# Attention with layer norms, then a top-1 routed expert feed-forward layer

A Trainium2 kernel in raw Bass, and a series of changes to it. Each change is traced through the code, then its result is given.

The kernel runs five engine queues, ordered by hand-placed semaphores. A pipeline over groups of 512 tokens normalizes rows, forms keys and queries as high and low float32r parts, computes scores in `ps_s`, transposes probabilities through `ps_t`, mixes values in `ps_u`, and routes each token to one expert. In one step the engines work on different groups at once: `g` for scores, `p` for mixing, `r` for routing, `u` for queries and `k` for normalization. The Pool engine scatters finished rows into an expert-sorted DRAM table, counted on `rows_out`. When both counts are complete, sync loads the expert indices (`experts_known`), and a second loop over 128-row blocks applies the chosen expert and scatters the results.

## The inputs

The reference program's inputs, by name, type and shape:

~~~text
L0_attn_x: float32 [4, 1024, 128]
L0_attn_Wq: float32 [128, 128]
L0_attn_Wk: float32 [128, 128]
L0_attn_Wv: float32 [128, 128]
L0_ffn_w_router: float32 [128, 8]
L0_ffn_b_router: float32 [8]
L0_ffn_w1: float32 [8, 128, 256]
L0_ffn_b1: float32 [8, 256]
L0_ffn_w2: float32 [8, 256, 128]
L0_ffn_b2: float32 [8, 128]
~~~

## The kernel

This version passes the check below. Parts that the changes do not touch are left out, as marked.

~~~python
from contextlib import ExitStack
import concourse.bass as bass
from concourse import mybir
F32 = mybir.dt.float32
F32R = mybir.dt.float32r
BF16 = mybir.dt.bfloat16
I32 = mybir.dt.int32
ACT = mybir.ActivationFunctionType
ALU = mybir.AluOpType
AX = mybir.AxisListType
P = 128
EPS = 1e-5
ROUTE_STEPS = 20
WARM_START, WARM_NORM, WARM_SPLIT, WARM_TABLE = 12, 18, 10, 48
def build_layer(nc, x, Wq, Wk, Wv, w_router, b_router, w1, b1, w2, b2, out):
    B, N, D = x.shape
    E, _, H = w1.shape
    T = 4
    G = T * P
    GROUPS = B * N // G
    PER_BATCH = N // G
    KC = N // P
    HC = H // P
    NORM = float(D) ** -0.5
    BLOCKS = (B * N - E) // P + E
    ROW = 2 * D + 4
    C_PROB, C_TOKEN, C_EXPERT = 2 * D, 2 * D + 1, 2 * D + 2
    NO_TOKEN = 1 << 20
    RING = 8
    BLOCKS_PEELED = 2 * RING - 1
# ... lines 31 to 35 left out
    table = nc.dram_tensor("expert_rows", (BLOCKS * P, ROW), F32, kind="Internal").ap()
    table_blocks = table.rearrange("(n p) c -> n p c", p=P)
    with ExitStack() as ctx:
        def sb(name, shape, dt=F32):
            return ctx.enter_context(nc.sbuf_tensor(name, shape, dt))
        def sem(name):
            return ctx.enter_context(nc.semaphore(name))
# ... lines 43 to 63 left out
        br_rep = sb("br_rep", [P, E])
        ident = sb("ident", [P, P])
        before_f = sb("before_f", [P, P])
        before = sb("before", [P, P], BF16)
        ones = sb("ones", [P, P], BF16)
        descend = sb("descend", [P, E])
        steps128 = sb("steps128", [P, T, E])
        tokens = sb("tokens", [P, GROUPS * T], I32)
        experts_of = sb("experts_of", [1, BLOCKS], I32)
        pad_rows = sb("pad_rows", [P, ROW])
        row_sum = sb("row_sum", [P, 2, T])
        weight = sb("weight", [P, 2, T])
        neg_max = sb("neg_max", [P, 2, T])
        stats1 = sb("stats1", [P, 2, T, 6])
        mv1 = sb("mv1", [P, 2, T, 2])
        rstd1 = sb("rstd1", [P, 2, T])
        shift1 = sb("shift1", [P, 2, T])
        stats2 = sb("stats2", [P, T, 6])
        mv2 = sb("mv2", [P, T, 2])
        minus_half = sb("minus_half", [P, T])
        rstd2 = sb("rstd2", [P, T])
        shift2 = sb("shift2", [P, T])
        logit = sb("logit", [P, T, E])
        logit_max = sb("logit_max", [P, T])
        below = sb("below", [P, T, E])
        rank_key = sb("rank_key", [P, T, E])
# ... lines 90 to 107 left out
        def probs_tile(parity, j):
            at = (parity * T + j) * N
            return probs[:, at:at + N]
        at = [0]
        def carve(n):
            at[0] += n
            return probs[:, at[0] - n:at[0]]
# ... lines 115 to 121 left out
        ps_s = [ctx.enter_context(nc.psum_tensor(f"ps_s{n}", [P, N], F32)) for n in range(2)]
        ps_t = [ctx.enter_context(nc.psum_tensor(f"ps_t{n}", [P, G], F32)) for n in range(2)]
        ps_u = ctx.enter_context(nc.psum_tensor("ps_u", [P, G], F32))
        ps_m = ctx.enter_context(nc.psum_tensor("ps_m", [P, G], F32))
# ... lines 126 to 160 left out
        ln2 = sem("ln2")
        scale2 = sem("scale2")
        xn2_ready = sem("xn2_ready")
        xn2T_psum = sem("xn2T_psum")
        xn2T_ready = sem("xn2T_ready")
        logit_psum = sem("logit_psum")
        pick = sem("pick")
        exps_ready = sem("exps_ready")
        prob_ready = sem("prob_ready")
        chosen_ready = sem("chosen_ready")
        counts_psum = sem("counts_psum")
        counts_ready = sem("counts_ready")
        numbered = sem("numbered")
        route = sem("route")
        last_scatters = sem("last_scatters")
        rows_out = [sem(f"rows_out{n}") for n in range(2)]
        experts_known = sem("experts_known")
        b_in = [sem(f"b_in{n}") for n in range(RING)]
        b_x_psum = sem("b_x_psum")
        b_xT = sem("b_xT")
        b_token = sem("b_token")
        b_up = sem("b_up")
        b_hidden = sem("b_hidden")
        b_t_psum = sem("b_t_psum")
# ... lines 185 to 189 left out
        def wait(eng, s, value):
            if not isinstance(value, int) or value > 0:
                eng.wait_ge(s, value)
        def apart(eng):
            eng.sem_inc(passed, 1)
        def parts(s, b):
            found = [2 * b + s + d for d in (0, -1, -2, 2, 1)]
            found = [v if not isinstance(v, int) or 0 <= v < GROUPS else None for v in found]
            return found
        def ps_att(r):
            return ps_s[0] if is_last(r) else ps_m
        def is_first(g):
            return isinstance(g, int) and g == 0
        def is_last(r):
            return isinstance(r, int) and r == GROUPS - 1
        LAST = GROUPS + 2
        LOOP_FROM, LOOP_TO = 1, (GROUPS - 2) // 2
        def pipeline(eng, step):
            for i in range(2 * LOOP_FROM):
                step(i % 2, i // 2)
            with eng.Fori(LOOP_FROM, LOOP_TO) as b:
                for s in range(2):
                    step(s, b)
            for i in range(2 * LOOP_TO, LAST):
                step(i % 2, i // 2)
        LN1_STEPS = 2 * T
        LN2_STEPS = 2 * T
        POSITION_STEP = 16
        PICK_STEPS = 6
        CONSTS = 4 + E + T + 1 + 3 + 1
# ... lines 220 to 223 left out
        def number(a, n):
            return a + RING * n
        def uses(a, n):
            return a // RING + n
        def experts_from(engine, at, count):
            cells = experts_of[0:1, bass.ds(at, count)]
            return nc.values_load_multi_w_load_instructions(
                cells, engines=[engine], min_val=0, max_val=E - 1,
                skip_runtime_bounds_check_because="each is an index among E experts, or a padding row's 0")[1]
        def blocks(eng, step, engine=None):
            def rounds(first, last, n):
                at = max(first - 3, 0)
                known = engine and experts_from(engine, number(at, n), last - at)
                for a in range(first, last):
                    step(a, n, known and [known[max(a - d, 0) - at] for d in (3, 2, 1, 0)])
            rounds(0, RING, 0)
            rounds(RING, BLOCKS_PEELED, 0)
            with eng.Fori(0, (BLOCKS - BLOCKS_PEELED) // RING) as n:
                rounds(BLOCKS_PEELED, BLOCKS_PEELED + RING, n)
        block = ctx.enter_context(nc.Block())
        @block.sync
        def _(sp):
            sp.dma_start(x_all[:, 0:T, :], x_tiles[:, 0:T, :]).then_inc(x_in[0], 16)
            sp.dma_start(wq_sb[:, :], Wq).then_inc(qk_in, 16)
            sp.dma_start(wk_sb[:, :], Wk).then_inc(qk_in, 16)
            sp.dma_start(x_all[:, T:2 * T, :], x_tiles[:, T:2 * T, :]).then_inc(x_in[1], 16)
            sp.dma_start(wv_sb[:, :], Wv).then_inc(v_in, 16)
            sp.dma_start(wr_sb[:, :], w_router).then_inc(router_in, 16)
            sp.dma_start(br_rep[:, :], b_router.partition_broadcast(P)).then_inc(router_in, 16)
            sp.dma_start(x_all[:, 2 * T:, :], x_tiles[:, 2 * T:, :]).then_inc(x_in[2], 16)
            def load_values(b):
                for h in range(2):
                    sp.wait_ge(xn_ready, T * (2 * b + h + 1))
                    apart(sp)
                    wait(sp, mixed, KC * (2 * b - 1) + T * h + T)
                    apart(sp)
                    sp.dma_start(values[:, T * h:T * h + T, :], xn[:, h, :, :]).then_inc(values_in[h], 16)
            load_values(0)
            sp.dma_start(w1_sb[:, :, :], w1.rearrange("e d h -> d e h")).then_inc(experts_in, 16)
            for c in range(HC):
                sp.dma_start(w2_sb[:, :, c, :], w2[:, c * P:(c + 1) * P, :].rearrange("e p d -> p e d"))\
                  .then_inc(experts_in, 16)
            sp.dma_start(b1_rep[:, :, :], b1.partition_broadcast(P)).then_inc(experts_in, 16)
            sp.dma_start(b2_rep[:, :, :], b2.partition_broadcast(P)).then_inc(experts_in, 16)
            with sp.Fori(1, B) as b:
                load_values(b)
            for n in range(2):
                sp.wait_ge(rows_out[n], 16 + 16 * T * GROUPS // 2)
            sp.wait_ge(pT_psum, KC * GROUPS)
            first_rows = table_blocks[:, 0, C_EXPERT:C_EXPERT + 1].rearrange("n c -> c n")
            sp.dma_start(experts_of[0:1, :], first_rows.bitcast(I32),
                         allow_slow_non_contiguous=True).then_inc(experts_known, 16)
            def load_block(a, n, _):
                free = number(a, n) + 1 - RING
                wait(sp, b_done, free)
                apart(sp)
                wait(sp, b_token, free)
                apart(sp)
                rows = table_blocks[bass.ds(number(a, n), 1), :, :].rearrange("n p c -> p (n c)")
                sp.dma_start(block_in[a % RING], rows).then_inc(b_in[a % RING], 16)
            blocks(sp, load_block)
            for n in range(RING):
                sp.wait_ge(b_out[n], 16 * len(range(n, BLOCKS, RING)))
        @block.gpsimd
        def _(pool):
            pool.memset(ident[:, :], 0.0).then_inc(ident_ready, 1)
            pool.wait_ge(ident_ready, 1)
            pool.affine_select(out=ident[:, :], in_=ident[:, :], compare_op=ALU.not_equal, fill=1.0,
                               base=0, pattern=[[-1, P]], channel_multiplier=1).then_inc(ident_ready, 1)
            pool.memset(minus_half[:, :], -0.5).then_inc(half_ready, 1)
            pool.wait_ge(half_ready, 1)
            def rsqrt(mv, rstd, shift, step):
                count, base = step
                pool.tensor_scalar(rstd, mv[:, :, 1], EPS, None, ALU.add).then_inc(count, 1)
                pool.wait_ge(count, base + 1)
                pool.tensor_tensor(rstd, rstd, minus_half[:, :], ALU.pow).then_inc(count, 1)
                pool.wait_ge(count, base + 2)
                pool.tensor_tensor(shift, mv[:, :, 0], rstd, ALU.mult).then_inc(count, 1)
                pool.wait_ge(count, base + 3)
                apart(pool)
                pool.tensor_scalar(shift, shift, -1.0, None, ALU.mult).then_inc(count, 1)
            def scale_rows(k, s):
                pool.wait_ge(ln1, LN1_STEPS * k + LN1_STEPS)
                wait(pool, xn_ready, T * (k - 1))
                apart(pool)
                rsqrt(mv1[:, s, :, :], rstd1[:, s, :], shift1[:, s, :], (scale1, 4 * k))
            def scale_x1(r):
                pool.wait_ge(ln2, LN2_STEPS * r + LN2_STEPS)
                wait(pool, xn2_ready, T * r)
                apart(pool)
                rsqrt(mv2[:, :, :], rstd2[:, :], shift2[:, :], (scale2, 4 * r))
            for k in range(2):
                scale_rows(k, k)
            pool.memset(pad_rows[:, :], 0.0).then_inc(pads_ready, 1)
            pool.wait_ge(pads_ready, 1)
            pool.memset(pad_rows[:, C_TOKEN:C_TOKEN + 1].bitcast(I32), NO_TOKEN).then_inc(pads_ready, 1)
            pool.wait_ge(pads_ready, 2)
            table_columns = table.rearrange("(n p) c -> p n c", p=P)
            for n, (lo, hi) in enumerate(((0, BLOCKS // 2), (BLOCKS // 2, BLOCKS))):
                pool.dma_start(table_columns[:, lo:hi, :],
                             pad_rows[:, :].unsqueeze(1).to_broadcast([P, hi - lo, ROW])).then_inc(rows_out[n], 16)
            pool.memset(before_f[:, :], 1.0).then_inc(consts, 1)
            pool.wait_ge(consts, 1)
# ... lines 327 to 333 left out
            for j in range(T):
                pool.memset(steps128[:, j, :], float(P * j)).then_inc(consts, 1)
            pool.iota(tokens[:, :], pattern=[[P, GROUPS * T]], base=0, channel_multiplier=1).then_inc(consts, 1)
            for state in (cap, nxt, scan):
                pool.memset(state[:], 0.0).then_inc(consts, 1)
            pool.memset(pay[:, :, :, ROW - 1:ROW], 0.0).then_inc(consts, 1)
            pool.wait_ge(consts, CONSTS)
            def number_rows(r, s, b):
                wait(pool, rows_out[s], 16 + (b - 1) * 16 * T)
                apart(pool)
                pool.tensor_copy(pay_i[:, s, :, C_TOKEN], tokens[:, bass.ds(r * T, T)]).then_inc(numbered, 1)
                pool.wait_ge(pick, PICK_STEPS * r + 5)
                apart(pool)
                pool.tensor_scalar(pay_i[:, s, :, C_EXPERT], best_key[:, :], -1.0, float(E),
                                   ALU.mult, ALU.add).then_inc(numbered, 1)
            def scatter_rows(r, s):
                pool.wait_ge(route, ROUTE_STEPS * r + POSITION_STEP)
                apart(pool)
                pool.wait_ge(numbered, 2 * r + 2)
                pool.wait_ge(xn2_ready, T * r + T)
                pool.wait_ge(x1_ready, T * r + T)
                pool.wait_ge(prob_ready, 2 * r + 2)
                apart(pool)
                for j in range(T):
                    pool.indirect_dma_start(
                        out=table[:, :], out_offset=bass.IndirectOffsetOnAxis(ap=position[:, s, j:j + 1], axis=0),
                        in_=pay[:, s, j, :], in_offset=None,
                        bounds_check=BLOCKS * P - 1, oob_is_err=False).then_inc(rows_out[s], 16)
                    if is_last(r) and j == 2:
                        pool.sem_inc(last_scatters, 1)
            def step(s, b):
                g, p, r, k, u = parts(s, b)
                if r is not None:
                    scale_x1(r)
                if k is not None:
                    scale_rows(k, s)
                if r is not None:
                    if is_last(r):
                        scatter_rows(r - 1, 1 - s)
                    number_rows(r, s, b)
                    if g is not None or p is None:
                        scatter_rows(r, s)
                elif s == 1:
                    for n in range(2):
                        pool.wait_ge(rows_out[n], 16)
            pipeline(pool, step)
            def scatter_block(a, n, _):
                pool.wait_ge(b_done, number(a, n) + 1)
                apart(pool)
                pool.wait_ge(b_token, number(a, n) + 1)
                apart(pool)
                pool.indirect_dma_start(
                    out=out_rows, in_=block_out[a % RING], in_offset=None,
                    out_offset=bass.IndirectOffsetOnAxis(
                        ap=block_token[a % RING], axis=0),
                    bounds_check=B * N - 1, oob_is_err=False).then_inc(b_out[a % RING], 16)
            blocks(pool, scatter_block)
        @block.vector
        def _(dve):
            tt = dve.tensor_tensor
            def stats(src, bn, mv, count, base, part):
                if part in (0, None):
                    for j in range(T):
                        dve.bn_stats(out=bn[:, j, :], in_=src(j)).then_inc(count, 1)
                if part in (1, None):
                    for j in range(T):
                        dve.wait_ge(count, base + j + 1)
                        apart(dve)
                        dve.bn_aggr(out=mv[:, j, :], in_=bn[:, j, :]).then_inc(count, 1)
            def stats1_of(k, s, part=None):
                if part in (0, None):
                    if isinstance(k, int) and k < 2:
                        dve.wait_ge(x_in[k], 16)
                    else:
                        dve.wait_ge(x_in[2], 16)
                    wait(dve, scale1, 4 * (k - 1))
                stats(lambda j: x_all[:, bass.ds(k * T + j, 1), :].rearrange("p a d -> p (a d)"),
                      stats1[:, s, :, :], mv1[:, s, :, :], ln1, LN1_STEPS * k, part)
            def norm_rows(k, s):
                dve.wait_ge(scale1, 4 * k + 4)
                wait(dve, xT_psum, k - 1)
                wait(dve, values_in[s], 16 * (k // 2))
                for j in range(T):
                    dve.tensor_scalar(xn[:, s, j, :], x_all[:, k * T + j, :], rstd1[:, s, j:j + 1],
                                      shift1[:, s, j:j + 1], ALU.mult, ALU.add).then_inc(xn_ready, 1)
            def xT_lo_of(k, ps=ps_m):
                dve.wait_ge(xT_hi, k + 1)
                cols = bass.ds(k * G, G)
                tt(keysT[:, 1, cols], ps[:, :], keysT[:, 0, cols].bitcast(F32), ALU.subtract).then_inc(xT_lo, 1)
            def q_lo_of(k, s):
                dve.wait_ge(q_hi, k + 1)
                tt(qT[:, s, 1, :], ps_m[:, :], qT[:, s, 0, :].bitcast(F32), ALU.subtract).then_inc(q_lo, 1)
            stats1_of(0, 0)
            stats1_of(1, 1)
            dve.wait_ge(m_hi, 1)
            tt(m_hl[:, 1, :], ps_t[0][:, 0:D], m_hl[:, 0, :].bitcast(F32), ALU.subtract).then_inc(m_lo, 1)
            norm_rows(0, 0)
            xT_lo_of(0)
            q_lo_of(0, 0)
            xT_lo_of(1, ps_u)
            def step(s, b):
                g, p, r, k, u = parts(s, b)
                q = 1 - s
                def row_max(j):
                    if g is None:
                        return
                    dve.wait_ge(s_psum, T * g + j + 1)
                    wait(dve, exp_ready, T * (g - 2) + j + 1)
                    dve.tensor_reduce(out=neg_max[:, s, j:j + 1], in_=ps_s[j % 2][:, :], axis=AX.X,
                                      op=ALU.max, negate=True).then_inc(max_ready, 1)
                def evacuate(c):
                    if p is None:
                        return
                    dve.wait_ge(pT_psum, KC * p + c + 1)
                    wait(dve, mixed, KC * p + c - 1)
                    dve.tensor_copy(probsT[:, c % 2, :], ps_t[c % 2][:, :]).then_inc(pT_copied[c % 2], 1)
                def weights():
                    dve.wait_ge(exp_ready, T * p + T)
                    dve.reciprocal(weight[:, q, :], row_sum[:, q, :]).then_inc(weight_ready, 1)
                    dve.wait_ge(weight_ready, 2 * p + 1)
                    dve.tensor_scalar(weight[:, q, :], weight[:, q, :], NORM, None, ALU.mult)\
                       .then_inc(weight_ready, 1)
                def residual(j):
                    if j == 0:
                        dve.wait_ge(att_psum, r + 1)
                        dve.wait_ge(weight_ready, 2 * r + 2)
                        wait(dve, rows_out[s], 16 + (b - 1) * 16 * T)
                    dve.scalar_tensor_tensor(
                        pay[:, s, j, D:2 * D], ps_att(r)[:, j * D:(j + 1) * D], weight[:, s, j:j + 1],
                        x_all[:, bass.ds(r * T + j, 1), :].rearrange("p a d -> p (a d)"),
                        ALU.mult, ALU.add).then_inc(x1_ready, 1)
                def stats2_of(part):
                    if part == 0:
                        dve.wait_ge(x1_ready, T * r + T)
                        wait(dve, scale2, 4 * r)
                    stats(lambda j: pay[:, s, j, D:2 * D], stats2, mv2, ln2, LN2_STEPS * r, part)
                def choose():
# ... lines 471 to 473 left out
                    tt(logit[:, :, :], ps_m[:, 0:T * E].rearrange("p (t e) -> p t e", e=E),
                       over_tiles(br_rep[:, :]), ALU.add).then_inc(pick, 1)
                    dve.wait_ge(pick, PICK_STEPS * r + 1)
                    dve.tensor_reduce(out=logit_max[:, :], in_=logit[:, :, :], axis=AX.X,
# ... lines 478 to 484 left out
                    dve.scalar_tensor_tensor(rank_key[:, :, :], below[:, :, :], 0.0, over_tiles(descend[:, :]),
                                             ALU.is_ge, ALU.mult).then_inc(pick, 1)
                    dve.wait_ge(pick, PICK_STEPS * r + 4)
                    dve.tensor_reduce(out=best_key[:, :], in_=rank_key[:, :, :], axis=AX.X,
# ... lines 489 to 493 left out
                    tt(chosen[:, s, :, :], rank_key[:, :, :], per_expert(best_key[:, :]), ALU.is_equal)\
                        .then_inc(pick, 1)
                def place_rows(r, s, part):
                    last = [0 if part == 0 else 9]
                    def did(ins):
                        ins.then_inc(route, 1)
                        last[0] += 1
                    def after(n):
                        dve.wait_ge(route, ROUTE_STEPS * r + n)
# ... lines 503 to 542 left out
                    after(17)
                    did(tt(nxt[:, :], nxt[:, :], moved[:, :], ALU.add))
                    did(tt(scan[:, 0, E - 1:E], scan[:, 0, E - 1:E], scan[:, 3, 2 * E - 1:2 * E],
                           ALU.add))
                    assert last[0] == ROUTE_STEPS
                def probability():
                    dve.wait_ge(exps_ready, r + 1)
                    dve.reduce_sum(exp_sum[:, :], exps[:, :, :], axis=AX.X).then_inc(prob_ready, 1)
                    dve.wait_ge(prob_ready, 2 * r + 1)
                    dve.reciprocal(pay[:, s, :, C_PROB], exp_sum[:, :]).then_inc(prob_ready, 1)
                if is_first(g):
                    stats1_of(k, s)
                    row_max(0)
                    row_max(1)
                    q_lo_of(u, q)
                    norm_rows(k, s)
                    row_max(2)
                    row_max(3)
                    xT_lo_of(k)
                    dve.wait_ge(router_in, 32)
                    dve.wait_ge(consts, CONSTS)
                    return
                row_max(0)
                if p is not None:
                    weights()
# ... lines 568 to 597 left out
            def hidden_of(a, n, expert):
                t = number(a, n)
                dve.wait_ge(b_up, t + 1)
                wait(dve, b_t_psum, t - 1)
                tt(hidden[a % 2], ps_up(a), b1_rep[:, bass.ds(expert, 1), :].rearrange("p a h -> p (a h)"),
                   ALU.add).then_inc(b_hidden, 1)
            def output_of(a, n, expert):
                t = number(a, n)
                rows = block_in[a % RING]
                dve.wait_ge(b_down, t + 1)
                dve.wait_ge(b_in[a % RING], 16 * (uses(a, n) + 1))
                tt(block_y[a % 2], ps_down(a), b2_rep[:, bass.ds(expert, 1), :].rearrange("p a d -> p (a d)"),
                   ALU.add).then_inc(b_biased, 1)
                dve.wait_ge(b_biased, t + 1)
                wait(dve, b_out[a % RING], 16 * uses(a, n))
                dve.scalar_tensor_tensor(block_out[a % RING], block_y[a % 2], rows[:, C_PROB:C_PROB + 1],
                                         rows[:, D:2 * D], ALU.mult, ALU.add).then_inc(b_done, 1)
            dve.wait_ge(experts_known, 16)
            def block_step(a, n, experts):
                hidden_of(a, n, experts[3])
                if a > 2:
                    output_of(a - 3, n, experts[0])
# ... lines 620 to 623 left out
        @block.scalar
        def _(act):
            ln_apply = lambda dst, src, rstd, shift: act.activation(dst, src, ACT.Identity, bias=shift, scale=rstd)
            def norm1(k, s, batch):
                act.wait_ge(scale1, 4 * k + 4)
                wait(act, xT_psum, k - 1)
                wait(act, values_in[s], 16 * batch)
                for j in range(T):
                    ln_apply(xn[:, s, j, :], x_all[:, bass.ds(k * T + j, 1), :].rearrange("p a d -> p (a d)"),
                             rstd1[:, s, j:j + 1], shift1[:, s, j:j + 1]).then_inc(xn_ready, 1)
            def xT_hi_of(k, ps=ps_m):
                act.wait_ge(xT_psum, k + 1)
                act.copy(keysT[:, 0, bass.ds(k * G, G)], ps[:, :]).then_inc(xT_hi, 1)
            def q_hi_of(k, s):
                act.wait_ge(q_psum, k + 1)
                wait(act, s_psum, T * (k - 2) + T)
                act.copy(qT[:, s, 0, :], ps_m[:, :]).then_inc(q_hi, 1)
            act.wait_ge(m_psum, 1)
            act.copy(m_hl[:, 0, :], ps_t[0][:, 0:D]).then_inc(m_hi, 1)
            xT_hi_of(0)
            norm1(1, 1, 0)
            q_hi_of(0, 0)
            xT_hi_of(1, ps_u)
            def step(s, b):
                g, p, r, k, u = parts(s, b)
                q = 1 - s
                def exponentials(j):
                    if g is None:
                        return
                    act.wait_ge(max_ready, T * g + j + 1)
                    if j == 0:
                        wait(act, pT_psum, KC * (g - 2) + KC)
                        wait(act, weight_ready, 2 * (g - 2) + 2)
                    act.activation(probs_tile(s, j), ps_s[j % 2][:, :], ACT.Exp, bias=neg_max[:, s, j:j + 1],
                                   accum_out=row_sum[:, s, j:j + 1]).then_inc(exp_ready, 1)
                def evacuate(c):
                    if p is None:
                        return
                    act.wait_ge(pT_psum, KC * p + c + 1)
                    wait(act, mixed, KC * p + c - 1)
                    act.copy(probsT[:, c % 2, :], ps_t[c % 2][:, :]).then_inc(pT_copied[c % 2], 1)
                def norm2():
                    act.wait_ge(scale2, 4 * r + 4)
                    wait(act, rows_out[s], 16 + (b - 1) * 16 * T)
                    for j in range(T):
                        ln_apply(pay[:, s, j, 0:D], pay[:, s, j, D:2 * D], rstd2[:, j:j + 1],
                                 shift2[:, j:j + 1]).then_inc(xn2_ready, 1)
                def mixed_out(v, parity):
                    act.wait_ge(mixed, KC * v + KC)
                    wait(act, att_psum, v)
                    act.copy(mixedT[:, parity, :], ps_u[:, :]).then_inc(mixedT_ready, 1)
                if r is not None and not is_last(r):
                    mixed_out(r, s)
                if is_first(g):
                    act.wait_ge(wvT_psum, 1)
                    act.copy(wvT[:, :], ps_t[1][:, 0:D]).then_inc(wvT_ready, 1)
                    exponentials(0)
                    q_hi_of(u, q)
                    exponentials(1)
                    exponentials(2)
                    exponentials(3)
                    xT_hi_of(k)
                    return
                evacuate(0)
                evacuate(1)
                exponentials(0)
# ... lines 690 to 725 left out
            def transposed(a, n):
                t = number(a, n)
                act.wait_ge(b_x_psum, t + 1)
                wait(act, b_up, t - 1)
                act.copy(block_T[a % 2], ps_in(a)).then_inc(b_xT, 1)
            def tokens_of(a, n):
                act.wait_ge(b_in[a % RING], 16 * (uses(a, n) + 1))
                wait(act, b_out[a % RING], 16 * uses(a, n))
                apart(act)
                act.copy(block_token[a % RING], block_in[a % RING][:, C_TOKEN:C_TOKEN + 1].bitcast(I32))\
                   .then_inc(b_token, 1)
            def relu(a, n):
                t = number(a, n)
                act.wait_ge(b_t_psum, t + 1)
                wait(act, b_down, t - 1)
                act.activation(hiddenT[a % 2], ps_hidden(a), ACT.Relu).then_inc(b_relu, 1)
            def block_step(a, n, _):
                transposed(a, n)
                if a > 1:
                    relu(a - 2, n)
                tokens_of(a, n)
# ... lines 747 to 750 left out
        def _(pe):
            HI_LO = ((0, 0), (0, 1), (1, 0))
            def transpose_rows(k, s, ps=ps_m):
                pe.wait_ge(xn_ready, T * k + T)
                for j in range(T):
                    last = pe.transpose(ps[:, j * P:(j + 1) * P], xn[:, s, j, :], ident[:, :])
                last.then_inc(xT_psum, 1)
            def queries(k):
                pe.wait_ge(xT_lo, k + 1)
                for n, (wh, xh) in enumerate(HI_LO):
                    last = pe.matmul(ps_m[:, :], m_hl[:, wh, :], keysT[:, xh, bass.ds(k * G, G)],
                                     start=(n == 0), stop=(n == 2))
                last.then_inc(q_psum, 1)
            def keep_warm(count, bank=ps_s[1]):
                for _ in range(count):
                    pe.transpose(bank[:, 0:P], ident[:, :], ident[:, :])
            pe.wait_ge(ident_ready, 2)
            keep_warm(WARM_START)
            pe.wait_ge(qk_in, 32)
            pe.matmul(ps_t[0][:, 0:D], wq_sb[:, :], wk_sb[:, :], start=True, stop=True).then_inc(m_psum, 1)
            pe.wait_ge(v_in, 16)
            pe.transpose(ps_t[1][:, 0:D], wv_sb[:, :], ident[:, :]).then_inc(wvT_psum, 1)
            keep_warm(WARM_NORM)
            transpose_rows(0, 0)
            keep_warm(WARM_SPLIT)
            pe.wait_ge(m_lo, 1)
            queries(0)
            transpose_rows(1, 1, ps_u)
            keep_warm(WARM_SPLIT)
            def step(s, b):
                g, p, r, k, u = parts(s, b)
                q = 1 - s
                def logits(j):
                    if g is None:
                        return
                    if j == 0:
                        pe.wait_ge(q_lo, g + 1)
                        pe.wait_ge(xT_lo, PER_BATCH * (b + 1))
                    wait(pe, exp_ready, T * g + j - 1)
                    for n, (qh, kh) in enumerate(HI_LO):
                        for h in range(N // G):
                            last = pe.matmul(ps_s[j % 2][:, h * G:(h + 1) * G], qT[:, s, qh, j * P:(j + 1) * P],
                                             keysT[:, kh, bass.ds(b * N + h * G, G)],
                                             start=(n == 0), stop=(n == 2))
                    last.then_inc(s_psum, 1)
                def transposes(c):
                    if p is None:
                        return
                    if c == 0:
                        pe.wait_ge(exp_ready, T * p + T)
                    wait(pe, pT_copied[c % 2], T * p + c // 2)
                    for j in range(T):
                        last = pe.transpose(ps_t[c % 2][:, j * P:(j + 1) * P],
                                            probs_tile(q, j)[:, c * P:(c + 1) * P], ident[:, :])
                    last.then_inc(pT_psum, 1)
                def mix(c):
                    if p is None:
                        return
                    if c % T == 0:
                        pe.wait_ge(values_in[c // T], 16 * (b + 1 - q))
                    if c == 0:
                        wait(pe, mixedT_ready, p)
                    pe.wait_ge(pT_copied[c % 2], T * p + c // 2 + 1)
                    pe.matmul(ps_u[:, :], values[:, c, :], probsT[:, c % 2, :],
                              start=(c == 0), stop=(c == KC - 1)).then_inc(mixed, 1)
                def attend(v, parity):
                    pe.wait_ge(mixedT_ready, v + 1)
                    if is_last(v):
                        pe.wait_ge(exp_ready, T * GROUPS)
                    else:
                        wait(pe, counts_ready, v)
                        pe.wait_ge(xT_lo, k if k is not None else GROUPS)
                    for j in range(T):
                        last = pe.matmul(ps_att(v)[:, j * D:(j + 1) * D],
                                         mixedT[:, parity, j * P:(j + 1) * P], wvT[:, :],
                                         start=True, stop=True)
                    last.then_inc(att_psum, 1)
                def transpose_xn2():
                    pe.wait_ge(xn2_ready, T * r + T)
                    pe.wait_ge(x1_ready, T * r + T)
                    if is_last(r):
                        pe.wait_ge(counts_ready, r)
                    pe.wait_ge(q_lo, GROUPS if u is None else u + 1)
                    for j in range(T):
                        last = pe.transpose(ps_m[:, j * P:(j + 1) * P], pay[:, s, j, 0:D], ident[:, :])
                    last.then_inc(xn2T_psum, 1)
                def router():
                    pe.wait_ge(xn2T_ready, r + 1)
                    for j in range(T):
                        last = pe.matmul(ps_m[:, j * E:(j + 1) * E], xn2T[:, j * P:(j + 1) * P], wr_sb[:, :],
                                         start=True, stop=True)
                    last.then_inc(logit_psum, 1)
                def count():
                    pe.wait_ge(pick, PICK_STEPS * r + 1)
                    pe.wait_ge(chosen_ready, r + 1)
                    for j in range(T + 1):
                        out_j = ps_m[:, j * E:(j + 1) * E]
                        for i in range(min(j, T)):
                            last = pe.matmul(out_j, ones[:, :], chosen_b[:, i, :], start=(i == 0),
                                             stop=(j == T and i == T - 1))
                        if j < T:
                            last = pe.matmul(out_j, before[:, :], chosen_b[:, j, :], start=(j == 0), stop=True)
                    last.then_inc(counts_psum, 1)
                if is_first(g):
                    logits(0)
                    logits(1)
                    queries(u)
                    logits(2)
                    logits(3)
                    pe.wait_ge(q_lo, u + 1)
                    transpose_rows(k, s)
                    keep_warm(WARM_SPLIT, ps_u)
                    pe.wait_ge(wvT_ready, 1)
                    pe.wait_ge(router_in, 32)
                    pe.wait_ge(consts, CONSTS)
                    return
                if r is None:
                    logits(0)
                transposes(0)
                transposes(1)
                if r is not None:
                    logits(0)
                mix(0)
                if r is not None and not is_last(r):
                    attend(r, s)
                transposes(2)
                mix(1)
                logits(1)
                transposes(3)
                mix(2)
                transposes(4)
# ... lines 882 to 918 left out
            pe.wait_ge(experts_in, 16 * (3 + HC))
            pe.wait_ge(counts_ready, GROUPS)
            def transpose_block(a, n):
                pe.wait_ge(b_in[a % RING], 16 * (uses(a, n) + 1))
                wait(pe, b_xT, number(a, n) - 1)
                pe.transpose(ps_in(a), block_in[a % RING][:, 0:D], ident[:, :]).then_inc(b_x_psum, 1)
            def up(a, n, expert):
                t = number(a, n)
                pe.wait_ge(b_xT, t + 1)
                wait(pe, b_hidden, t - 1)
                pe.matmul(ps_up(a), block_T[a % 2], w1_sb[:, bass.ds(expert, 1), :].rearrange("p a h -> p (a h)"),
                          start=True, stop=True).then_inc(b_up, 1)
            def transpose_hidden(a, n):
                t = number(a, n)
                pe.wait_ge(b_hidden, t + 1)
                wait(pe, b_relu, t - 1)
                for c in range(HC):
                    last = pe.transpose(ps_hidden(a)[:, c * P:(c + 1) * P], hidden[a % 2][:, c * P:(c + 1) * P],
                                        ident[:, :])
                last.then_inc(b_t_psum, 1)
            def down(a, n, expert):
                t = number(a, n)
                pe.wait_ge(b_relu, t + 1)
                wait(pe, b_biased, t - 1)
                for c in range(HC):
                    last = pe.matmul(ps_down(a), hiddenT[a % 2][:, c * P:(c + 1) * P],
                                     w2_sb[:, bass.ds(expert, 1), c, :].rearrange("p a d -> p (a d)"),
                                     start=(c == 0), stop=(c == HC - 1))
                last.then_inc(b_down, 1)
            pe.wait_ge(last_scatters, 1)
            keep_warm(WARM_TABLE)
            pe.wait_ge(experts_known, 16)
            def block_step(a, n, experts):
                transpose_block(a, n)
                if a > 1:
                    transpose_hidden(a - 2, n)
                if a > 2:
                    down(a - 3, n, experts[0])
                up(a, n, experts[3])
            blocks(pe, block_step, mybir.EngineType.PE)
# ... lines 959 to 965 left out
_INS = ['L0_attn_x', 'L0_attn_Wq', 'L0_attn_Wk', 'L0_attn_Wv', 'L0_ffn_w_router', 'L0_ffn_b_router',
        'L0_ffn_w1', 'L0_ffn_b1', 'L0_ffn_w2', 'L0_ffn_b2']
def kernel(**inputs):
# ... lines 969 to 974 left out
    for name in _INS:
        a = _np.ascontiguousarray(inputs[name])
        arrays[f"in_{name}"] = a
        args.append(nc.dram_tensor(f"in_{name}", a.shape, _mybir.dt.from_np(a.dtype), kind="ExternalInput").ap())
    shape = inputs['L0_attn_x'].shape
    out = nc.dram_tensor("out", shape, _mybir.dt.from_np(_np.dtype("float32")), kind="ExternalOutput").ap()
# ... lines 981 to 984 left out
~~~

## The check

Each version is built for the chip and then run in the instruction-level simulator with its race detector on. The run must end, and the outputs must be finite and agree with the reference within bounds. A version can fail by a data race (a PSUM bank conflict among them), a semaphore race, a deadlock, NaN or inf, wrong values, a read of memory that it has not written, or a refusal by the build. The simulator fills memory that was never written with NaN and refuses most reads of bytes that still belong to an earlier tile.

## Change 1, to the kernel above

~~~diff
--- before.py
+++ after.py
@@ -761,9 +761,9 @@
                     last = pe.matmul(ps_m[:, :], m_hl[:, wh, :], keysT[:, xh, bass.ds(k * G, G)],
                                      start=(n == 0), stop=(n == 2))
                 last.then_inc(q_psum, 1)
-            def keep_warm(count, bank=ps_s[1]):
+            def keep_warm(count):
                 for _ in range(count):
-                    pe.transpose(bank[:, 0:P], ident[:, :], ident[:, :])
+                    pe.transpose(ps_t[0][:, D:D + P], ident[:, :], ident[:, :])
             pe.wait_ge(ident_ready, 2)
             keep_warm(WARM_START)
             pe.wait_ge(qk_in, 32)
@@ -859,7 +859,7 @@
                     logits(3)
                     pe.wait_ge(q_lo, u + 1)
                     transpose_rows(k, s)
-                    keep_warm(WARM_SPLIT, ps_u)
+                    keep_warm(WARM_SPLIT)
                     pe.wait_ge(wvT_ready, 1)
                     pe.wait_ge(router_in, 32)
                     pe.wait_ge(consts, CONSTS)
~~~

The change drops the `bank` parameter of `keep_warm` and sends all its transposes to `ps_t[0][:, D:D + P]` instead of `ps_s[1]` or `ps_u`. Two things are to be checked: whether the tensor engine's writes to `ps_t[0]` are kept apart from the reads of `ps_t[0][:, 0:D]` that fill `m_hl`, and whether the warm-up in the first step is ordered before `transposes(0)` fills `ps_t[0]`.

`ps_t[0]` is `[P, G]` in float32, 512 columns of 4 bytes, which is one 2 KiB PSUM bank. After `pe.matmul(ps_t[0][:, 0:D], ...)` raises `m_psum`, the scalar engine reads that bank in `act.copy(m_hl[:, 0, :], ps_t[0][:, 0:D])`, behind `act.wait_ge(m_psum, 1)` alone. The tensor engine meanwhile passes `pe.wait_ge(v_in, 16)`, which counts the load of `Wv`, and reaches `keep_warm(WARM_NORM)`: 18 transposes into columns `D:D + P` of the same bank. Its wait on `m_lo` stands only later, before `queries(0)`.

The columns are disjoint, but the Trainium skill's page on PSUM counts a collision per bank and quadrant, whatever the bytes. Nothing orders those writes against the scalar copy. The vector `tt` into `m_hl[:, 1, :]` reads the bank unprotected too, but it comes second, behind `m_hi`.

The first step's `keep_warm(WARM_SPLIT)` stands behind the `m_lo` wait and ahead of `transposes(0)` on one queue, whose matmuls complete in program order. That place holds. The scalar read of `ps_t[0]` races with the warm-up.

Verdict: it fails with a data race.

Result: the version failed with a data race.

~~~text
PsumBankConflict: PSUM bank conflict (core 0): Activation READ(ps_t0) and the earlier PE WRITE(ps_t0) both use PSUM bank 4, partitions 0-31, and nothing orders them: the earlier instruction is PE instruction #31 and engine Activation is only synchronized with PE instructions through #13. Two engines may not access one 2048-byte PSUM bank within the same 32-partition quadrant at the same time, reads included and whether or not their bytes overlap (here partitions 0-127 on PE and 0-127 on Activation): the bank is one single-ported RAM per partition and the hardware does not arbitrate. On trn2 the NEFF runs to completion and NRT reports TRAINIUM_NC_ERROR_TYPE_PSUM_COLLISION (NRT_EXEC_COMPLETED_WITH_ERR, code 1004), a colliding read can return corrupted data and a colliding Activation or DVE write is mostly dropped; measured for every pairing of a PE write, an Activation read or write and a DVE read or write in one block, clean across quadrants and across banks. Order the two with a semaphore wait, or put them on different banks. (neuron-cc's scheduler fences such pairs, in a pass concourse does not run; Tile serializes the accesses to each PSUM bank.)
[cut]
~~~

## Change 2, to the kernel above

~~~diff
--- before.py
+++ after.py
@@ -240,6 +240,7 @@
             rounds(RING, BLOCKS_PEELED, 0)
             with eng.Fori(0, (BLOCKS - BLOCKS_PEELED) // RING) as n:
                 rounds(BLOCKS_PEELED, BLOCKS_PEELED + RING, n)
+        WARM_AT = H
         block = ctx.enter_context(nc.Block())
         @block.sync
         def _(sp):
@@ -761,9 +762,9 @@
                     last = pe.matmul(ps_m[:, :], m_hl[:, wh, :], keysT[:, xh, bass.ds(k * G, G)],
                                      start=(n == 0), stop=(n == 2))
                 last.then_inc(q_psum, 1)
-            def keep_warm(count, bank=ps_s[1]):
+            def keep_warm(count):
                 for _ in range(count):
-                    pe.transpose(bank[:, 0:P], ident[:, :], ident[:, :])
+                    pe.transpose(ps_s[1][:, WARM_AT:WARM_AT + P], ident[:, :], ident[:, :])
             pe.wait_ge(ident_ready, 2)
             keep_warm(WARM_START)
             pe.wait_ge(qk_in, 32)
@@ -856,20 +857,16 @@
                     logits(1)
                     queries(u)
                     logits(2)
-                    logits(3)
                     pe.wait_ge(q_lo, u + 1)
                     transpose_rows(k, s)
-                    keep_warm(WARM_SPLIT, ps_u)
+                    logits(3)
                     pe.wait_ge(wvT_ready, 1)
                     pe.wait_ge(router_in, 32)
                     pe.wait_ge(consts, CONSTS)
                     return
-                if r is None:
-                    logits(0)
                 transposes(0)
                 transposes(1)
-                if r is not None:
-                    logits(0)
+                logits(0)
                 mix(0)
                 if r is not None and not is_last(r):
                     attend(r, s)
@@ -945,8 +942,6 @@
                                      w2_sb[:, bass.ds(expert, 1), c, :].rearrange("p a d -> p (a d)"),
                                      start=(c == 0), stop=(c == HC - 1))
                 last.then_inc(b_down, 1)
-            pe.wait_ge(last_scatters, 1)
-            keep_warm(WARM_TABLE)
             pe.wait_ge(experts_known, 16)
             def block_step(a, n, experts):
                 transpose_block(a, n)
~~~

The change points `keep_warm` at columns of `ps_s[1]` from `WARM_AT`, moves `logits(3)` and the early `logits(0)` behind transposes, and drops two warm-ups and the `last_scatters` wait. Two things are to be checked: whether every wait in the new tensor-engine order is met by increments not queued behind it, and whether the block phase's remaining waits cover what `last_scatters` ordered.

In the first step `g` is 0, `u` is 1 and `k` is 2. `transpose_rows(k, s)`, now ahead of `logits(3)`, needs `q_lo` 2 and `xn_ready` 12. The vector queue supplies both from `q_lo_of(u, q)` and `norm_rows(k, s)`, behind `stats1_of(k, s)`, `row_max(0)` and `row_max(1)`; these need `s_psum` 2 and `queries(u)`, all issued earlier. `logits(3)` then needs `exp_ready` 2, from `exponentials(1)`. In the second step `transposes(0)` needs `exp_ready` 4, which the first step's `exponentials(3)` gives, and `transposes(1)` waits for 0, which `wait` skips. `row_max(0)` needs `s_psum` 5 from `logits(0)` directly behind them. No wait is met from behind itself.

Sync waits for both `rows_out[n]` at `16 + 16 * T * GROUPS // 2`, their totals, before the DMA that raises `experts_known`. The tensor engine keeps `pe.wait_ge(experts_known, 16)`, which follows every scatter; `last_scatters` followed only the issue of the third.

The remaining warm-ups write `ps_s[1]` ahead of `logits(1)` on the same queue, and its first reader, `row_max(1)`, waits for `s_psum` 2.

Verdict: it passes the check.

Result: the version passed the check.

## Change 3, on top of change 2

~~~diff
--- before.py
+++ after.py
@@ -11,7 +11,7 @@
 P = 128
 EPS = 1e-5
 ROUTE_STEPS = 20
-WARM_START, WARM_NORM, WARM_SPLIT, WARM_TABLE = 12, 18, 10, 48
+WARM_START, WARM_NORM, WARM_SPLIT, WARM_TABLE = 14, 24, 14, 22
 def build_layer(nc, x, Wq, Wk, Wv, w_router, b_router, w1, b1, w2, b2, out):
     B, N, D = x.shape
     E, _, H = w1.shape
@@ -74,10 +74,10 @@
         row_sum = sb("row_sum", [P, 2, T])
         weight = sb("weight", [P, 2, T])
         neg_max = sb("neg_max", [P, 2, T])
-        stats1 = sb("stats1", [P, 2, T, 6])
-        mv1 = sb("mv1", [P, 2, T, 2])
-        rstd1 = sb("rstd1", [P, 2, T])
-        shift1 = sb("shift1", [P, 2, T])
+        stats1 = sb("stats1", [P, T, 6])
+        mv1 = sb("mv1", [P, T, 2])
+        rstd1 = sb("rstd1", [P, T])
+        shift1 = sb("shift1", [P, T])
         stats2 = sb("stats2", [P, T, 6])
         mv2 = sb("mv2", [P, T, 2])
         minus_half = sb("minus_half", [P, T])
@@ -295,26 +295,26 @@
             pool.wait_ge(half_ready, 1)
             def rsqrt(mv, rstd, shift, step):
                 count, base = step
-                pool.tensor_scalar(rstd, mv[:, :, 1], EPS, None, ALU.add).then_inc(count, 1)
+                pool.tensor_scalar(rstd[:, :], mv[:, :, 1], EPS, None, ALU.add).then_inc(count, 1)
                 pool.wait_ge(count, base + 1)
-                pool.tensor_tensor(rstd, rstd, minus_half[:, :], ALU.pow).then_inc(count, 1)
+                pool.tensor_tensor(rstd[:, :], rstd[:, :], minus_half[:, :], ALU.pow).then_inc(count, 1)
                 pool.wait_ge(count, base + 2)
-                pool.tensor_tensor(shift, mv[:, :, 0], rstd, ALU.mult).then_inc(count, 1)
+                pool.tensor_tensor(shift[:, :], mv[:, :, 0], rstd[:, :], ALU.mult).then_inc(count, 1)
                 pool.wait_ge(count, base + 3)
                 apart(pool)
-                pool.tensor_scalar(shift, shift, -1.0, None, ALU.mult).then_inc(count, 1)
-            def scale_rows(k, s):
+                pool.tensor_scalar(shift[:, :], shift[:, :], -1.0, None, ALU.mult).then_inc(count, 1)
+            def scale_rows(k):
                 pool.wait_ge(ln1, LN1_STEPS * k + LN1_STEPS)
-                wait(pool, xn_ready, T * (k - 1))
+                wait(pool, xn_ready, T * k)
                 apart(pool)
-                rsqrt(mv1[:, s, :, :], rstd1[:, s, :], shift1[:, s, :], (scale1, 4 * k))
+                rsqrt(mv1, rstd1, shift1, (scale1, 4 * k))
             def scale_x1(r):
                 pool.wait_ge(ln2, LN2_STEPS * r + LN2_STEPS)
                 wait(pool, xn2_ready, T * r)
                 apart(pool)
-                rsqrt(mv2[:, :, :], rstd2[:, :], shift2[:, :], (scale2, 4 * r))
+                rsqrt(mv2, rstd2, shift2, (scale2, 4 * r))
             for k in range(2):
-                scale_rows(k, k)
+                scale_rows(k)
             pool.memset(pad_rows[:, :], 0.0).then_inc(pads_ready, 1)
             pool.wait_ge(pads_ready, 1)
             pool.memset(pad_rows[:, C_TOKEN:C_TOKEN + 1].bitcast(I32), NO_TOKEN).then_inc(pads_ready, 1)
@@ -360,14 +360,14 @@
                         out=table[:, :], out_offset=bass.IndirectOffsetOnAxis(ap=position[:, s, j:j + 1], axis=0),
                         in_=pay[:, s, j, :], in_offset=None,
                         bounds_check=BLOCKS * P - 1, oob_is_err=False).then_inc(rows_out[s], 16)
-                    if is_last(r) and j == 2:
+                    if is_last(r) and j == 0:
                         pool.sem_inc(last_scatters, 1)
             def step(s, b):
                 g, p, r, k, u = parts(s, b)
                 if r is not None:
                     scale_x1(r)
                 if k is not None:
-                    scale_rows(k, s)
+                    scale_rows(k)
                 if r is not None:
                     if is_last(r):
                         scatter_rows(r - 1, 1 - s)
@@ -407,16 +407,9 @@
                         dve.wait_ge(x_in[k], 16)
                     else:
                         dve.wait_ge(x_in[2], 16)
-                    wait(dve, scale1, 4 * (k - 1))
+                    wait(dve, scale1, 4 * k)
                 stats(lambda j: x_all[:, bass.ds(k * T + j, 1), :].rearrange("p a d -> p (a d)"),
-                      stats1[:, s, :, :], mv1[:, s, :, :], ln1, LN1_STEPS * k, part)
-            def norm_rows(k, s):
-                dve.wait_ge(scale1, 4 * k + 4)
-                wait(dve, xT_psum, k - 1)
-                wait(dve, values_in[s], 16 * (k // 2))
-                for j in range(T):
-                    dve.tensor_scalar(xn[:, s, j, :], x_all[:, k * T + j, :], rstd1[:, s, j:j + 1],
-                                      shift1[:, s, j:j + 1], ALU.mult, ALU.add).then_inc(xn_ready, 1)
+                      stats1, mv1, ln1, LN1_STEPS * k, part)
             def xT_lo_of(k, ps=ps_m):
                 dve.wait_ge(xT_hi, k + 1)
                 cols = bass.ds(k * G, G)
@@ -425,10 +418,9 @@
                 dve.wait_ge(q_hi, k + 1)
                 tt(qT[:, s, 1, :], ps_m[:, :], qT[:, s, 0, :].bitcast(F32), ALU.subtract).then_inc(q_lo, 1)
             stats1_of(0, 0)
-            stats1_of(1, 1)
             dve.wait_ge(m_hi, 1)
             tt(m_hl[:, 1, :], ps_t[0][:, 0:D], m_hl[:, 0, :].bitcast(F32), ALU.subtract).then_inc(m_lo, 1)
-            norm_rows(0, 0)
+            stats1_of(1, 1)
             xT_lo_of(0)
             q_lo_of(0, 0)
             xT_lo_of(1, ps_u)
@@ -556,7 +548,6 @@
                     row_max(0)
                     row_max(1)
                     q_lo_of(u, q)
-                    norm_rows(k, s)
                     row_max(2)
                     row_max(3)
                     xT_lo_of(k)
@@ -631,7 +622,7 @@
                 wait(act, values_in[s], 16 * batch)
                 for j in range(T):
                     ln_apply(xn[:, s, j, :], x_all[:, bass.ds(k * T + j, 1), :].rearrange("p a d -> p (a d)"),
-                             rstd1[:, s, j:j + 1], shift1[:, s, j:j + 1]).then_inc(xn_ready, 1)
+                             rstd1[:, j:j + 1], shift1[:, j:j + 1]).then_inc(xn_ready, 1)
             def xT_hi_of(k, ps=ps_m):
                 act.wait_ge(xT_psum, k + 1)
                 act.copy(keysT[:, 0, bass.ds(k * G, G)], ps[:, :]).then_inc(xT_hi, 1)
@@ -641,6 +632,7 @@
                 act.copy(qT[:, s, 0, :], ps_m[:, :]).then_inc(q_hi, 1)
             act.wait_ge(m_psum, 1)
             act.copy(m_hl[:, 0, :], ps_t[0][:, 0:D]).then_inc(m_hi, 1)
+            norm1(0, 0, 0)
             xT_hi_of(0)
             norm1(1, 1, 0)
             q_hi_of(0, 0)
@@ -678,6 +670,7 @@
                 if is_first(g):
                     act.wait_ge(wvT_psum, 1)
                     act.copy(wvT[:, :], ps_t[1][:, 0:D]).then_inc(wvT_ready, 1)
+                    norm1(k, s, b + 1)
                     exponentials(0)
                     q_hi_of(u, q)
                     exponentials(1)
~~~

The change makes `stats1`, `mv1`, `rstd1` and `shift1` single-buffered, replaces `norm_rows` with `norm1` on the scalar engine, and alters the warm-up counts. Two things are to be checked: whether the waits on `scale1` and `xn_ready` let each group's last reader finish before these buffers are rewritten, and whether the scalar and vector queues, with `norm1` ahead of `exponentials(0)`, wait on each other without a cycle.

`stats1_of` now waits for `scale1` at `4 * k`. `rsqrt` adds 4 per group, and its third addition marks the last read of `mv1`, so group k's statistics are written after the Pool engine has finished group k-1. `scale_rows` itself waited for that group's eight `ln1` steps, so `stats1` was read as well. `scale_rows(k)` waits for `xn_ready` at `T * k`, and `norm1` attaches one increment to each of its four activations reading `rstd1` and `shift1`. Each buffer's last reader has finished before the rewrite.

In the first step `norm1(k, s, b + 1)` needs `scale1` 12, `xT_psum` 1 and `values_in[0]` 16. `scale_rows(2)` needs `ln1` 24, from `stats1_of(k, s)` at the head of the vector step, and `xn_ready` 8, from the scalar engine's own `norm1(1, 1, 0)`. `values_in[0]` follows `xn_ready` 4, and `xT_psum` 1 follows `transpose_rows(0, 0)`. None needs `exponentials(0)`. Earlier, `norm1(0, 0, 0)` needs `scale1` 4, and through it `ln1` 8 from `stats1_of(0, 0)`, queued ahead of the `m_hi` wait. The waits close no circle.

The four warm-ups, of 14, 24, 14 and 14 transposes, still precede `logits(1)`.

Verdict: it passes the check.

Result: the version passed the check.

## Change 4, on top of change 3

~~~diff
--- before.py
+++ after.py
@@ -11,7 +11,6 @@
 P = 128
 EPS = 1e-5
 ROUTE_STEPS = 20
-WARM_START, WARM_NORM, WARM_SPLIT, WARM_TABLE = 14, 24, 14, 22
 def build_layer(nc, x, Wq, Wk, Wv, w_router, b_router, w1, b1, w2, b2, out):
     B, N, D = x.shape
     E, _, H = w1.shape
@@ -172,7 +171,6 @@
         counts_ready = sem("counts_ready")
         numbered = sem("numbered")
         route = sem("route")
-        last_scatters = sem("last_scatters")
         rows_out = [sem(f"rows_out{n}") for n in range(2)]
         experts_known = sem("experts_known")
         b_in = [sem(f"b_in{n}") for n in range(RING)]
@@ -240,7 +238,6 @@
             rounds(RING, BLOCKS_PEELED, 0)
             with eng.Fori(0, (BLOCKS - BLOCKS_PEELED) // RING) as n:
                 rounds(BLOCKS_PEELED, BLOCKS_PEELED + RING, n)
-        WARM_AT = H
         block = ctx.enter_context(nc.Block())
         @block.sync
         def _(sp):
@@ -360,8 +357,6 @@
                         out=table[:, :], out_offset=bass.IndirectOffsetOnAxis(ap=position[:, s, j:j + 1], axis=0),
                         in_=pay[:, s, j, :], in_offset=None,
                         bounds_check=BLOCKS * P - 1, oob_is_err=False).then_inc(rows_out[s], 16)
-                    if is_last(r) and j == 0:
-                        pool.sem_inc(last_scatters, 1)
             def step(s, b):
                 g, p, r, k, u = parts(s, b)
                 if r is not None:
@@ -755,22 +750,15 @@
                     last = pe.matmul(ps_m[:, :], m_hl[:, wh, :], keysT[:, xh, bass.ds(k * G, G)],
                                      start=(n == 0), stop=(n == 2))
                 last.then_inc(q_psum, 1)
-            def keep_warm(count):
-                for _ in range(count):
-                    pe.transpose(ps_s[1][:, WARM_AT:WARM_AT + P], ident[:, :], ident[:, :])
-            pe.wait_ge(ident_ready, 2)
-            keep_warm(WARM_START)
             pe.wait_ge(qk_in, 32)
             pe.matmul(ps_t[0][:, 0:D], wq_sb[:, :], wk_sb[:, :], start=True, stop=True).then_inc(m_psum, 1)
+            pe.wait_ge(ident_ready, 2)
             pe.wait_ge(v_in, 16)
             pe.transpose(ps_t[1][:, 0:D], wv_sb[:, :], ident[:, :]).then_inc(wvT_psum, 1)
-            keep_warm(WARM_NORM)
             transpose_rows(0, 0)
-            keep_warm(WARM_SPLIT)
             pe.wait_ge(m_lo, 1)
             queries(0)
             transpose_rows(1, 1, ps_u)
-            keep_warm(WARM_SPLIT)
             def step(s, b):
                 g, p, r, k, u = parts(s, b)
                 q = 1 - s
~~~

The change removes `keep_warm`, its calls and constants and the `last_scatters` semaphore, and moves the tensor engine's `ident_ready` wait behind the first matmul. Two things are to be checked: whether every tensor-engine read of `ident` still follows the `ident_ready` wait, and whether the remaining semaphores alone order the writes to `ps_t`, `ps_m` and `ps_u` at the start, without the warm-up's time.

`ident_ready` receives 1 from the memset and 1 from `affine_select`, so `pe.wait_ge(ident_ready, 2)` means a finished identity. The one instruction now ahead of it, `pe.matmul(ps_t[0][:, 0:D], wq_sb[:, :], wk_sb[:, :], ...)`, reads two weights, covered by `qk_in` at 32 from two DMAs of 16. The first reader of `ident`, the transpose of `wv_sb`, stands behind the wait, as do both `transpose_rows` calls. Every read follows it.

`ps_t[0]` is read for `m_hl` until `m_lo` 1, which the tensor engine awaits before `queries(0)`, ahead of `transposes(0)`. `ps_t[1]` is read for `wvT`, and `pe.wait_ge(wvT_ready, 1)` stands near the end of the first step, ahead of `transposes(1)`. In `ps_m`, `queries(0)` waits for `xT_lo` 1 before overwriting the transposed rows, and `queries(u)` follows `logits(0)`, which waits for `q_lo` 1. `ps_u` is read until `xT_lo` 2, also awaited by `logits(0)`, ahead of `mix(0)`. No order rested on elapsed time.

The version it starts from enters the block phase on `experts_known` 16, so the deleted `last_scatters` increment served no wait.

Verdict: it passes the check.

Result: the version passed the check.

## Change 5, on top of change 3

~~~diff
--- before.py
+++ after.py
@@ -11,7 +11,6 @@
 P = 128
 EPS = 1e-5
 ROUTE_STEPS = 20
-WARM_START, WARM_NORM, WARM_SPLIT, WARM_TABLE = 14, 24, 14, 22
 def build_layer(nc, x, Wq, Wk, Wv, w_router, b_router, w1, b1, w2, b2, out):
     B, N, D = x.shape
     E, _, H = w1.shape
@@ -240,7 +239,6 @@
             rounds(RING, BLOCKS_PEELED, 0)
             with eng.Fori(0, (BLOCKS - BLOCKS_PEELED) // RING) as n:
                 rounds(BLOCKS_PEELED, BLOCKS_PEELED + RING, n)
-        WARM_AT = H
         block = ctx.enter_context(nc.Block())
         @block.sync
         def _(sp):
@@ -360,8 +358,6 @@
                         out=table[:, :], out_offset=bass.IndirectOffsetOnAxis(ap=position[:, s, j:j + 1], axis=0),
                         in_=pay[:, s, j, :], in_offset=None,
                         bounds_check=BLOCKS * P - 1, oob_is_err=False).then_inc(rows_out[s], 16)
-                    if is_last(r) and j == 0:
-                        pool.sem_inc(last_scatters, 1)
             def step(s, b):
                 g, p, r, k, u = parts(s, b)
                 if r is not None:
@@ -755,22 +751,15 @@
                     last = pe.matmul(ps_m[:, :], m_hl[:, wh, :], keysT[:, xh, bass.ds(k * G, G)],
                                      start=(n == 0), stop=(n == 2))
                 last.then_inc(q_psum, 1)
-            def keep_warm(count):
-                for _ in range(count):
-                    pe.transpose(ps_s[1][:, WARM_AT:WARM_AT + P], ident[:, :], ident[:, :])
-            pe.wait_ge(ident_ready, 2)
-            keep_warm(WARM_START)
             pe.wait_ge(qk_in, 32)
             pe.matmul(ps_t[0][:, 0:D], wq_sb[:, :], wk_sb[:, :], start=True, stop=True).then_inc(m_psum, 1)
+            pe.wait_ge(ident_ready, 2)
             pe.wait_ge(v_in, 16)
             pe.transpose(ps_t[1][:, 0:D], wv_sb[:, :], ident[:, :]).then_inc(wvT_psum, 1)
-            keep_warm(WARM_NORM)
             transpose_rows(0, 0)
-            keep_warm(WARM_SPLIT)
             pe.wait_ge(m_lo, 1)
             queries(0)
             transpose_rows(1, 1, ps_u)
-            keep_warm(WARM_SPLIT)
             def step(s, b):
                 g, p, r, k, u = parts(s, b)
                 q = 1 - s
~~~

The change removes `keep_warm` with its calls and constants and the increment of `last_scatters`, whose declaration stays, and moves the `ident_ready` wait behind the `m_psum` matmul. Two things are to be checked: whether no engine still waits on `last_scatters`, and whether the `ident_ready` wait still precedes the first transpose that reads `ident`.

The kernel's wait `pe.wait_ge(last_scatters, 1)` stood directly before `keep_warm(WARM_TABLE)`, and the version it starts from has already dropped both lines. There the tensor engine enters the block phase through `pe.wait_ge(experts_known, 16)`, raised by a sync DMA that is issued after both `rows_out[n]` totals. Removing the increment leaves a declared semaphore at 0 on which no queue is held.

`pe.wait_ge(ident_ready, 2)` now stands after the `m_psum` matmul and before `pe.wait_ge(v_in, 16)`. The matmul's operands are `wq_sb` and `wk_sb`, guarded by `qk_in` 32. The first transpose, `pe.transpose(ps_t[1][:, 0:D], wv_sb[:, :], ident[:, :])`, comes two lines later, so both Pool writes to `ident`, each counted by 1, have completed. The wait precedes the first use.

The deleted transposes wrote `ps_s[1]` and carried no increment, so no wait loses its source. `logits(j)` fills `ps_s[j % 2]` with `start=(n == 0)` on the first of three products, so the scores overwrite the whole of `ps_s[j % 2]` and need no earlier contents.

Verdict: it passes the check.

Result: the version passed the check.

## Change 6, on top of change 3

~~~diff
--- before.py
+++ after.py
@@ -11,7 +11,6 @@
 P = 128
 EPS = 1e-5
 ROUTE_STEPS = 20
-WARM_START, WARM_NORM, WARM_SPLIT, WARM_TABLE = 14, 24, 14, 22
 def build_layer(nc, x, Wq, Wk, Wv, w_router, b_router, w1, b1, w2, b2, out):
     B, N, D = x.shape
     E, _, H = w1.shape
@@ -360,8 +359,6 @@
                         out=table[:, :], out_offset=bass.IndirectOffsetOnAxis(ap=position[:, s, j:j + 1], axis=0),
                         in_=pay[:, s, j, :], in_offset=None,
                         bounds_check=BLOCKS * P - 1, oob_is_err=False).then_inc(rows_out[s], 16)
-                    if is_last(r) and j == 0:
-                        pool.sem_inc(last_scatters, 1)
             def step(s, b):
                 g, p, r, k, u = parts(s, b)
                 if r is not None:
@@ -755,22 +752,15 @@
                     last = pe.matmul(ps_m[:, :], m_hl[:, wh, :], keysT[:, xh, bass.ds(k * G, G)],
                                      start=(n == 0), stop=(n == 2))
                 last.then_inc(q_psum, 1)
-            def keep_warm(count):
-                for _ in range(count):
-                    pe.transpose(ps_s[1][:, WARM_AT:WARM_AT + P], ident[:, :], ident[:, :])
-            pe.wait_ge(ident_ready, 2)
-            keep_warm(WARM_START)
             pe.wait_ge(qk_in, 32)
             pe.matmul(ps_t[0][:, 0:D], wq_sb[:, :], wk_sb[:, :], start=True, stop=True).then_inc(m_psum, 1)
+            pe.wait_ge(ident_ready, 2)
             pe.wait_ge(v_in, 16)
             pe.transpose(ps_t[1][:, 0:D], wv_sb[:, :], ident[:, :]).then_inc(wvT_psum, 1)
-            keep_warm(WARM_NORM)
             transpose_rows(0, 0)
-            keep_warm(WARM_SPLIT)
             pe.wait_ge(m_lo, 1)
             queries(0)
             transpose_rows(1, 1, ps_u)
-            keep_warm(WARM_SPLIT)
             def step(s, b):
                 g, p, r, k, u = parts(s, b)
                 q = 1 - s
~~~

The change deletes `keep_warm`, its calls, the warm-up counts and the `last_scatters` increment, keeps `WARM_AT` and the semaphore's declaration, and places the `ident_ready` wait after the first matmul. Two things are to be checked: whether the matmul into `ps_t[0]` needs nothing beyond `qk_in`, and whether `m_lo`, `xT_lo` and `xn_ready` alone order `queries(0)` and both `transpose_rows` calls.

The matmul reads `wq_sb` and `wk_sb` and writes `ps_t[0][:, 0:D]`. Each weight's DMA adds 16 to `qk_in`, so `pe.wait_ge(qk_in, 32)` is the full total and means that both have landed. The matmul is now the first instruction on the tensor queue to write PSUM, and its `start=True` overwrites whatever those columns held. It does not read `ident`; the transpose of `wv_sb`, which does, stands behind `pe.wait_ge(ident_ready, 2)`. The matmul needs only `qk_in`.

`transpose_rows(0, 0)` waits for `xn_ready` 4, the four activations of `norm1(0, 0, 0)`. `queries(0)` reads both halves of `m_hl`: `m_lo` 1 covers them, since its producer waited for `m_hi`. It also waits for `xT_lo` 1, whose producer waited for `xT_hi` 1, so both reads of `ps_m` and both writes of group 0's `keysT` are done before `ps_m` is overwritten. `transpose_rows(1, 1, ps_u)` waits for `xn_ready` 8, which `norm1(1, 1, 0)` completes on the same in-order scalar queue, and it writes a different bank. The three semaphores order all three calls.

`last_scatters` has lost its increment, but the version it starts from enters the block phase on `experts_known`.

Verdict: it passes the check.

Result: the version passed the check.

## Change 7, on top of change 2

~~~diff
--- before.py
+++ after.py
@@ -11,7 +11,7 @@
 P = 128
 EPS = 1e-5
 ROUTE_STEPS = 20
-WARM_START, WARM_NORM, WARM_SPLIT, WARM_TABLE = 12, 18, 10, 48
+WARM_START, WARM_NORM, WARM_SPLIT, WARM_TABLE = 12, 18, 10, 56
 def build_layer(nc, x, Wq, Wk, Wv, w_router, b_router, w1, b1, w2, b2, out):
     B, N, D = x.shape
     E, _, H = w1.shape
@@ -240,7 +240,6 @@
             rounds(RING, BLOCKS_PEELED, 0)
             with eng.Fori(0, (BLOCKS - BLOCKS_PEELED) // RING) as n:
                 rounds(BLOCKS_PEELED, BLOCKS_PEELED + RING, n)
-        WARM_AT = H
         block = ctx.enter_context(nc.Block())
         @block.sync
         def _(sp):
@@ -762,9 +761,9 @@
                     last = pe.matmul(ps_m[:, :], m_hl[:, wh, :], keysT[:, xh, bass.ds(k * G, G)],
                                      start=(n == 0), stop=(n == 2))
                 last.then_inc(q_psum, 1)
-            def keep_warm(count):
+            def keep_warm(count, bank=ps_s[1]):
                 for _ in range(count):
-                    pe.transpose(ps_s[1][:, WARM_AT:WARM_AT + P], ident[:, :], ident[:, :])
+                    pe.transpose(bank[:, 0:P], ident[:, :], ident[:, :])
             pe.wait_ge(ident_ready, 2)
             keep_warm(WARM_START)
             pe.wait_ge(qk_in, 32)
@@ -857,9 +856,10 @@
                     logits(1)
                     queries(u)
                     logits(2)
+                    logits(3)
                     pe.wait_ge(q_lo, u + 1)
                     transpose_rows(k, s)
-                    logits(3)
+                    keep_warm(WARM_SPLIT, ps_u)
                     pe.wait_ge(wvT_ready, 1)
                     pe.wait_ge(router_in, 32)
                     pe.wait_ge(consts, CONSTS)
~~~

The change restores the `bank` parameter of `keep_warm`, the warm-up into `ps_u` and the earlier place of `logits(3)`, removes `WARM_AT` and raises `WARM_TABLE`. Two things are to be checked: whether all reads of `ps_u` by `xT_hi_of` and `xT_lo_of` finish before the warm-up writes it, and whether `logits(0)` behind `transposes(1)` leaves no cycle of waits in the second step.

`xT_hi_of(1, ps_u)` on the scalar engine and `xT_lo_of(1, ps_u)` on the vector engine read `ps_u`. The second waits for `xT_hi` 2, so `xT_lo` 2 covers both reads. `logits(0)`, first in the tensor engine's first step, waits for `PER_BATCH * (b + 1)`, which is 2, and `keep_warm(WARM_SPLIT, ps_u)` stands behind it. The next writer, `mix(0)`, is on the same engine, where the Trainium skill's page on TensorE says matmuls complete in program order. `ps_u` is safe.

In the second step `p` is 0. `transposes(0)` needs `exp_ready` 4 from `exponentials(3)` of the first step, whose maximum needs `s_psum` 4 from that step's `logits(3)`. Back in its earlier place, `logits(3)` needs `exp_ready` 2, which rests on `row_max(1)` and on `queries(u)`, both satisfied by tensor work ahead of it. `transposes(1)` waits for 0 copies. `row_max(0)` then needs `s_psum` 5, which `logits(0)` gives directly behind the transposes. No circle remains.

The warm-ups into `ps_s[1][:, 0:P]` precede `logits(1)`, and the version it starts from no longer calls `keep_warm(WARM_TABLE)`.

Verdict: it passes the check.

Result: the version passed the check.

## Change 8, on top of change 3

~~~diff
--- before.py
+++ after.py
@@ -360,8 +360,6 @@
                         out=table[:, :], out_offset=bass.IndirectOffsetOnAxis(ap=position[:, s, j:j + 1], axis=0),
                         in_=pay[:, s, j, :], in_offset=None,
                         bounds_check=BLOCKS * P - 1, oob_is_err=False).then_inc(rows_out[s], 16)
-                    if is_last(r) and j == 0:
-                        pool.sem_inc(last_scatters, 1)
             def step(s, b):
                 g, p, r, k, u = parts(s, b)
                 if r is not None:
@@ -935,6 +933,8 @@
                                      w2_sb[:, bass.ds(expert, 1), c, :].rearrange("p a d -> p (a d)"),
                                      start=(c == 0), stop=(c == HC - 1))
                 last.then_inc(b_down, 1)
+            pe.wait_ge(rows_out[1], 16 + 16 * T * GROUPS // 2 - 32)
+            keep_warm(WARM_TABLE)
             pe.wait_ge(experts_known, 16)
             def block_step(a, n, experts):
                 transpose_block(a, n)
~~~

The change removes the increment of `last_scatters` and has the tensor engine wait for `rows_out[1]` at 32 below its final count before `keep_warm(WARM_TABLE)`. Two things are to be checked: whether no wait on `last_scatters` remains, and whether `rows_out[1]` passes the waited value in a way that does not depend on the order in which outstanding scatters complete.

The version it starts from no longer holds `pe.wait_ge(last_scatters, 1)`; the tensor engine passed into the block phase on `experts_known`. Taking away `pool.sem_inc(last_scatters, 1)` therefore stalls no queue, and this place holds.

`rows_out[1]` receives 16 from the padding DMA and `16 * T`, or 64, from each odd group. The final group is odd, since `GROUPS` is `2 * B`. Its `number_rows` has waited until all earlier scatters on this semaphore were counted, at total minus 64. `scatter_rows` then issues four `indirect_dma_start` calls without a wait between them, each worth 16. The waited value, total minus 32, is the first two calls' worth in issue order.

All four can be in flight together, and each one's 16 arrives as single increments from DMA engines that finish independently. Completions of the third or fourth scatter can raise the count to that value while the first or second is unfinished, so the wait depends on completion order: a semaphore race on `rows_out[1]`. A chip would not be harmed, because only `keep_warm(WARM_TABLE)` stands between it and `pe.wait_ge(experts_known, 16)`.

Verdict: it fails with a semaphore race.

Result: the version failed with a semaphore race.

~~~text
SemaphoreRace: PE (I-4420) waits for semaphore $155 rows_out1 >= 240, which can be met by Pool (I-711) (incremented it to 224), Pool (I-714) (incremented it to 240) and also by Pool (I-717) (incremented it to 256), Pool (I-720) (incremented it to 272): on hardware the wait may pass after either.
~~~
